# A change to a kernel

A Trainium2 kernel in raw Bass. Each change is traced through the code before it is run; then its result is given, and at the end why.

## The inputs

The reference program's inputs, by name, type and shape:

~~~text
x: float32 [64, 128, 128]
ctx_1024: float32 [64, 77, 128]
fside_Bx16xSxS2_0: float32 [64, 16, 128, 77]
mask_Bx16xSxS2_bk0: bool [64, 16, 128, 77]
mask_Bx1x1xS2_if1: int32 [64, 1, 1, 77]
L0_xattn_Wq: float32 [128, 128]
L0_xattn_bq: float32 [128]
L0_xattn_Wk: float32 [128, 128]
L0_xattn_bk: float32 [128]
L0_xattn_Wv: float32 [128, 128]
L0_xattn_bv: float32 [128]
L0_xattn_W1: float32 [512, 128]
L0_xattn_b1: float32 [512]
L0_xattn_W2: float32 [128, 512]
L0_xattn_b2: float32 [128]
L0_xattn_ln_g: float32 [128]
L0_xattn_ln_b: float32 [128]
L1_xattn_Wq: float32 [128, 128]
L1_xattn_bq: float32 [128]
L1_xattn_Wk: float32 [128, 128]
L1_xattn_bk: float32 [128]
L1_xattn_Wv: float32 [128, 128]
L1_xattn_bv: float32 [128]
L1_xattn_Wo: float32 [128, 128]
L1_xattn_bo: float32 [128]
L1_xattn_gamma: float32 [128]
L1_xattn_beta: float32 [128]
L2_xattn_wv: float32 [8, 8]
L2_xattn_wk: float32 [8, 8]
L2_xattn_wq: float32 [8, 8]
L2_xattn_w_out: float32 [128, 128]
L2_xattn_b_out: float32 [128]
L2_xattn_g1: float32 [128]
L2_xattn_beta1: float32 [128]
L2_xattn_w_ff1: float32 [128, 512]
L2_xattn_b_ff1: float32 [512]
L2_xattn_w_ff2: float32 [512, 128]
L2_xattn_b_ff2: float32 [128]
L2_xattn_g2: float32 [128]
L2_xattn_beta2: float32 [128]
L3_xattn_attn_norm_w: float32 [128]
L3_xattn_to_qkv_w: float32 [128, 3072]
L3_xattn_to_out_w: float32 [1024, 128]
L3_xattn_persist_mem: float32 [16, 16, 64]
L3_xattn_mem_pool_norm_w: float32 [128]
L3_xattn_to_mem_tokens_w: float32 [128, 128]
L3_xattn_ff_norm_w: float32 [128]
L3_xattn_ff_w1: float32 [128, 682]
L3_xattn_ff_b1: float32 [682]
L3_xattn_ff_w2: float32 [341, 128]
L3_xattn_ff_b2: float32 [128]
~~~

## The kernel

This version passes the check below. Parts that the changes do not touch are left out, as marked.

~~~python
from contextlib import ExitStack
from dataclasses import dataclass
import numpy as np
import concourse.bass as bass
from concourse import mybir
F32 = mybir.dt.float32
BF16 = mybir.dt.bfloat16
I32 = mybir.dt.int32
U8 = mybir.dt.uint8
ACT = mybir.ActivationFunctionType
ALU = mybir.AluOpType
AX = mybir.AxisListType
T = 128
D = 128
C = 77
H = 16
DH = D // H
QH = 4
NQ = H // QH
QC = QH * C
VP = 32
# ... lines 22 to 26 left out
KH = 64
HD3 = H * KH
SEG = 64
# ... lines 30 to 32 left out
HC = 4
# ... lines 34 to 50 left out
    def __init__(self, new_semaphore, name, phases, parts=1, transfers=0):
        self.parts, self.transfers = parts, transfers
        self.sems = [new_semaphore(f"{name}_{s}") for s in range(2)] if transfers else [new_semaphore(name)]
        self.before, self.total = {}, 0
# ... lines 55 to 57 left out
    def sem(self, b):
        return self.sems[b.par if self.transfers else 0]
    def count(self, phase, b, part=0):
        before = self.before[phase]
        if self.transfers:
            return (b.pair + (before // 2 + 1)) * (16 * self.transfers)
        return b.pair * (2 * self.parts) + ((b.par + before) * self.parts + part + 1)
# ... lines 65 to 73 left out
        for par in range(2):
# ... lines 75 to 79 left out
def at(ap, b, per=1):
    return ap[bass.ds((b.pair * 2 + b.par) * per, per)]
def build_layers(nc, a, out):
    NB = a["x"].shape[0]
    PAIRS = NB // 2
    GROUPS = NB // GB
    with ExitStack() as ctx:
        def sb(name, shape, dt=F32):
            return ctx.enter_context(nc.sbuf_tensor("sb_" + name, shape, dt))
        def slots(name, shape, dt=F32, n=2):
            return [sb(f"{name}{s}", shape, dt) for s in range(n)]
        def sem(name):
            return ctx.enter_context(nc.semaphore(name))
        def scratch(name, shape):
            return nc.dram_tensor("scratch_" + name, shape, F32, kind="Internal").ap()
        bank = [ctx.enter_context(nc.psum_tensor(f"bank{i}", [128, 512], F32)) for i in range(8)]
        order = ["A0", "F0", "A1", "A2", "F2", "A3", "F3"]
        source, target = {}, {}
        held = a["x"]
        for ph in order:
            source[ph] = held
            held = out if ph == order[-1] else scratch("after_" + ph, [NB, T, D])
            target[ph] = held
        vmem_dram = scratch("vmem", [NB, HD3])
        ident = sb("ident", [128, 128])
# ... lines 105 to 111 stand in the diff
        onesb = sb("onesb", [1, T], BF16)
        minus_half = sb("minus_half", [128, GB])
        ln_eps = sb("ln_eps", [128, GB])
        consts = [(ident, a["c_ident"]), (headmask, a["c_headmask"])]
        def weight(name, shape, src):
            w = sb(name, shape)
            consts.append((w, src))
            return w
        def row_everywhere(name):
            n = a[name].shape[0]
            return weight(name, [128, n], a[name].partition_broadcast(128))
        def column(name):
            return weight(name, [128, 1], a[name].rearrange("(p a) -> p a", a=1))
        cross = {}
        for ph, p in (("A0", "L0_xattn_"), ("A1", "L1_xattn_"), ("A2", "L2_xattn_")):
            w = {k: weight(p + k, [D, D], a[p + k]) for k in ("wq", "wk", "wv")}
            if ph != "A2":
                w |= {k: column(p + k) for k in ("bq", "bk")}
                w["bv"] = row_everywhere(p + "bv")
            if ph == "A0":
                w["bo"] = w["bv"]
            else:
# ... lines 134 to 141 left out
        for ph, p in (("F0", "L0_xattn_"), ("F2", "L2_xattn_")):
# ... lines 143 to 151 left out
        wout3 = weight("wout3", [128, H // 2, D], a[p + "to_out_w"].rearrange("(c p) d -> p c d", p=128))
# ... lines 153 to 157 left out
        b1g = weight("b1g", [128, 2 * NG], a[p + "ffb1"])
        w2g = weight("w2g", [128, NG, D], a[p + "ffw2"])
        b2g = row_everywhere(p + "ff_b2")
        REGION = C * D
        region = sb("region", [128, REGION])
        class Carve:
            def __init__(self):
                self.used = 0
            def __call__(self, rows, cols):
                view = region[0:rows, self.used:self.used + cols]
                self.used += cols
                assert self.used <= REGION
                return view
            def slots(self, rows, cols):
                return [self(rows, cols) for _ in range(2)]
        carve = Carve()
        x_s = slots("x", [T, D])
        ctx_s = slots("ctx", [D, C])
        side_s = carve.slots(T, H * C)
        mask_s = slots("mask", [T, H * C], U8)
        keymask_s = slots("keymask", [1, C], I32)
        keybias_s = slots("keybias", [1, C], BF16)
# ... lines 180 to 186 stand in the diff
        scored_s = carve.slots(T, QC)
        shifted_s = carve.slots(T, QC)
        p_s = carve.slots(T, QC)
        pT_s = slots("pT", [C, QH * T])
        max_s = slots("max", [T, QH])
        att_s = carve.slots(128, NQ * T)
        rden_s = slots("rden", [T, H])
        o_s = slots("o", [T, D])
        oT_s = slots("oT", [D, T])
        t_s = slots("t", [T, D])
        stats_s = slots("stats", [T, 6])
        mv_s = slots("mv", [T, 2])
        var_s = slots("var", [T, 1])
        rstd_s = slots("rstd", [T, 1])
        z_s = slots("z", [T, D])
        zg_s = slots("zg", [T, D])
        y_s = slots("y", [T, D])
# ... lines 204 to 219 left out
        sumT = sb("sumT", [D, NB])
        kmemT = sb("kmemT", [128, H // 2, NB])
        carve = Carve()
# ... lines 223 to 225 left out
        ropeC = {k: carve.slots(T, HC * 2 * KH) for k in "qk"}
        ropeS = {k: carve.slots(T, HC * 2 * KH) for k in "qk"}
        turned = {k: carve.slots(T, HC * 2 * KH) for k in "qk"}
        turnedT = {k: carve.slots(128, HC * T) for k in "qk"}
        v3_s = carve.slots(T, HC * 2 * KH)
        kpre_s = slots("kpre", [128, H // 2, 2 * PRE])
        vpre_s = slots("vpre", [128, H // 4, 4, KH])
# ... lines 233 to 244 left out
        causal32, tri32 = denseT_s[0][:, 0:QC], denseT_s[1][:, 0:HC * SEG]
# ... lines 246 to 257 left out
        mem_kv = sem("mem_kv")
        mem_kv_kept = sem("mem_kv_kept")
        mem_stored = sem("mem_stored")
        weights_scaled = sem("weights_scaled")
        zeroed = sem("zeroed")
        first_loaded = sem("first_loaded")
        presets = sem("presets")
        N_LOADS = len(consts) + 12
        def event(name, phases, parts=1, transfers=0):
            return Event(sem, name, [(ph, NB if ph[0] == "A" else GROUPS) for ph in phases], parts, transfers)
        CROSS = ["A0", "A1", "A2"]
        X_loaded = event("X_loaded", CROSS, transfers=1)
        ctx_loaded = event("ctx_loaded", CROSS, transfers=1)
        side_loaded = event("side_loaded", ["A1"], transfers=1)
        mask_loaded = event("mask_loaded", ["A1"], transfers=1)
        keymask_loaded = event("keymask_loaded", ["A2"], transfers=1)
        keybias_made = event("keybias_made", ["A2"])
        kv_made = event("kv_made", CROSS)
# ... lines 276 to 282 stand in the diff
        q_kept = event("q_kept", CROSS)
        xb_made = event("xb_made", CROSS)
        s_made = event("s_made", CROSS, parts=NQ)
        s_weighted = event("s_weighted", ["A1"], parts=NQ)
        s_masked = event("s_masked", ["A1"], parts=NQ)
        max_made = event("max_made", CROSS, parts=NQ)
        shifted = event("shifted", CROSS, parts=NQ)
        exp_made = event("exp_made", CROSS, parts=NQ)
        pT_made = event("pT_made", CROSS, parts=NQ)
        pT_kept = event("pT_kept", CROSS, parts=NQ)
        att_made = event("att_made", CROSS, parts=NQ)
        att_kept = event("att_kept", CROSS)
        back_made = event("back_made", CROSS)
        den_inverted = event("den_inverted", CROSS)
        o_made = event("o_made", CROSS)
        oT_made = event("oT_made", ["A1", "A2"])
        oT_kept = event("oT_kept", ["A1", "A2"])
        proj_made = event("proj_made", ["A1", "A2"])
        sum_made = event("sum_made", CROSS)
        stats_made = event("stats_made", CROSS)
        mv_made = event("mv_made", CROSS)
        var_made = event("var_made", CROSS)
        rstd_made = event("rstd_made", CROSS)
        z_made = event("z_made", CROSS)
        zg_made = event("zg_made", CROSS)
        y_made = event("y_made", CROSS)
        y_stored = event("y_stored", CROSS, transfers=1)
# ... lines 310 to 371 left out
        SCALE = {"A0": DH ** -0.5, "A1": DH ** -0.5, "A2": D ** -0.5}
# ... lines 373 to 379 left out
        def quarter(ap, c):
            return ap[:, c * QC:(c + 1) * QC]
        def by_head(ap):
            return ap.rearrange("p (h k) -> p h k", k=C)
        def spread(col, n):
            return col.unsqueeze(2).to_broadcast([col.shape[0], col.shape[1], n])
        def phase_before(ph):
            return order[order.index(ph) - 1] if ph != order[0] else None
        def two_before(b, c):
            return (b if c >= 2 else b + -1), (c - 2) % NQ
        def cross_sync(sp, ph):
            prev = phase_before(ph)
            def load(b):
                if (b + -2).exists or prev in cross:
                    done = ctx_summed if ph == "A0" else kv_made
                    sp.wait_ge(done.sem(b + -2), done.count(ph, b + -2))
                sp.dma_start(ctx_s[b.par][:], at(a["ctxT"], b).rearrange("b d k -> (b d) k")).then_inc(ctx_loaded.sem(b), 16)
                if prev in FFS:
                    sp.wait_ge(fy_stored, (b.pair + (fy_before[prev] + 1)) * 16)
                elif prev:
                    sp.wait_ge(y_stored.sem(b), y_stored.count(prev, b))
                if (b + -2).exists or prev in cross:
                    sp.wait_ge(xT_made.sem(b + -2), xT_made.count(ph, b + -2))
                if (b + -2).exists or prev in cross:
                    sp.wait_ge(xb_made.sem(b + -2), xb_made.count(ph, b + -2))
                sp.dma_start(x_s[b.par][:], at(source[ph], b).rearrange("b t d -> (b t) d")).then_inc(X_loaded.sem(b), 16)
                if ph == "A1":
                    if (b + -2).exists:
                        sp.wait_ge(s_weighted.sem(b + -2), s_weighted.count(ph, b + -2, NQ - 1))
                    sp.dma_start(side_s[b.par][:], at(a["side"], b).rearrange("b t n -> (b t) n")).then_inc(side_loaded.sem(b), 16)
                    if (b + -2).exists:
                        sp.wait_ge(s_masked.sem(b + -2), s_masked.count(ph, b + -2, NQ - 1))
                    sp.dma_start(mask_s[b.par][:], at(a["mask"], b).rearrange("b t n -> (b t) n")).then_inc(mask_loaded.sem(b), 16)
                if ph == "A2":
                    if (b + -2).exists:
                        sp.wait_ge(keybias_made.sem(b + -2), keybias_made.count(ph, b + -2))
                    sp.dma_start(keymask_s[b.par][:], at(a["keymask"], b)).then_inc(keymask_loaded.sem(b), 16)
            def step(b, has):
                if has(2):
                    load(b + 2)
                if ph == "A0":
                    load_rest(sp, b)
                if has(-2):
                    sp.wait_ge(y_made.sem(b + -2), y_made.count(ph, b + -2))
                    sp.dma_start(at(target[ph], b + -2).rearrange("b t d -> (b t) d"), y_s[(b + -2).par][:]).then_inc(y_stored.sem(b + -2), 16)
            return NB, step
        def cross_tensor(pe, ph):
            w = cross[ph]
            def project_context(b):
                if (b + -1).exists:
                    pe.wait_ge(k_kept.sem(b + -1), k_kept.count(ph, b + -1))
                    pe.wait_ge(v_kept.sem(b + -1), v_kept.count(ph, b + -1))
                pe.wait_ge(ctx_loaded.sem(b), ctx_loaded.count(ph, b))
                nc.tensor.matmul(kv_bank[:, K_COL:K_COL + C], w["wk"][:], ctx_s[b.par][:], start=True, stop=True)
                nc.tensor.matmul(kv_bank[0:C, V_COL:V_COL + D], ctx_s[b.par][:], w["wv"][:], start=True, stop=True).then_inc(kv_made.sem(b), 1)
            def transpose_x(b):
                pe.wait_ge(X_loaded.sem(b), X_loaded.count(ph, b))
                if (b + -1).exists:
                    pe.wait_ge(q_kept.sem(b + -1), q_kept.count(ph, b + -1))
                nc.tensor.transpose(x_bank[:, 0:T], x_s[b.par][:], ident[:]).then_inc(xT_made.sem(b), 1)
            def project_queries(b):
# ... lines 441 to 448 stand in the diff
                done = s_weighted if ph == "A1" else shifted
                old, old_c = two_before(b, c)
# ... lines 451 to 463 stand in the diff
                if old.exists:
                    pe.wait_ge(pT_kept.sem(old), pT_kept.count(ph, old, old_c))
                for h in range(QH):
                    mm = nc.tensor.transpose(pT_bank[c % 2][0:C, h * T:(h + 1) * T], p_s[c % 2][:, h * C:(h + 1) * C], ident[:])
                mm.then_inc(pT_made.sem(b), 1)
            def attend(b, c):
                pe.wait_ge(pT_kept.sem(b), pT_kept.count(ph, b, c))
                if c == 0:
                    pe.wait_ge(v_kept.sem(b), v_kept.count(ph, b))
                    if (b + -1).exists:
                        pe.wait_ge(att_kept.sem(b + -1), att_kept.count(ph, b + -1))
                for h in range(QH):
                    head = c * QH + h
                    mm = nc.tensor.matmul(att_bank[VP * h:VP * h + VP, c * T:(c + 1) * T],
                                          v_s[b.par][:, head * VP:(head + 1) * VP], pT_s[c % 2][:, h * T:(h + 1) * T],
                                          start=True, stop=True)
                mm.then_inc(att_made.sem(b), 1)
            def back(b):
# ... lines 482 to 485 left out
                for c in range(NQ):
                    mm = nc.tensor.transpose(out_bank[:, c * T:(c + 1) * T], att_s[b.par][:, c * T:(c + 1) * T], ident[:])
                mm.then_inc(back_made.sem(b), 1)
# ... lines 489 to 525 left out
                    attend(b, 2)
                if has(-1) and ph != "A0":
                    project_out(b + -1)
            drive(pe, NB, step, reach=2)
        def cross_scalar(act, ph):
            w = cross[ph]
            def exps(b, c):
                act.wait_ge(shifted.sem(b), shifted.count(ph, b, c))
                old, old_c = two_before(b, c)
                if old.exists:
                    act.wait_ge(pT_made.sem(old), pT_made.count(ph, old, old_c))
                nc.scalar.activation(p_s[c % 2][:], shifted_s[c % 2][:], ACT.Exp, scale=SCALE[ph]).then_inc(exp_made.sem(b), 1)
            def keep_pT(b, c):
                act.wait_ge(pT_made.sem(b), pT_made.count(ph, b, c))
                old, old_c = two_before(b, c)
                if old.exists:
                    act.wait_ge(att_made.sem(old), att_made.count(ph, old, old_c))
                nc.scalar.activation(pT_s[c % 2][:], pT_bank[c % 2][0:C, :], ACT.Copy).then_inc(pT_kept.sem(b), 1)
# ... lines 544 to 550 stand in the diff
                else:
                    nc.scalar.activation(kT_s[b.par][:], src, ACT.Identity, bias=w["bk"][:, 0:1]).then_inc(k_kept.sem(b), 1)
            def keep_xT(b):
                act.wait_ge(xT_made.sem(b), xT_made.count(ph, b))
                if (b + -2).exists:
                    act.wait_ge(q_made.sem(b + -2), q_made.count(ph, b + -2))
                nc.scalar.activation(xT_s[b.par][:], x_bank[:, 0:T], ACT.Copy).then_inc(xT_kept.sem(b), 1)
            def keep_q(b):
                act.wait_ge(q_made.sem(b), q_made.count(ph, b))
                if (b + -2).exists:
                    act.wait_ge(s_made.sem(b + -2), s_made.count(ph, b + -2, NQ - 1))
                if ph == "A2":
                    nc.scalar.activation(qT_s[b.par][:], x_bank[:, Q_COL:Q_COL + T], ACT.Copy).then_inc(q_kept.sem(b), 1)
                else:
                    nc.scalar.activation(qT_s[b.par][:], x_bank[:, Q_COL:Q_COL + T], ACT.Identity, bias=w["bq"][:, 0:1]).then_inc(q_kept.sem(b), 1)
            def keep_att(b):
                act.wait_ge(att_made.sem(b), att_made.count(ph, b, NQ - 1))
                if (b + -2).exists:
# ... lines 569 to 600 left out
        def cross_vector(dve, ph):
            w = cross[ph]
            def shift(b, c):
                dve.wait_ge(s_made.sem(b), s_made.count(ph, b, c))
                src = by_head(scores_bank[c % 2][:, 0:QC])
# ... lines 606 to 610 left out
                nc.vector.tensor_tensor(by_head(shifted_s[c % 2][:]), src, spread(max_s[c % 2][:], C), ALU.subtract)\
                    .then_inc(shifted.sem(b), 1)
            def weigh(b, c):
                dve.wait_ge(s_made.sem(b), s_made.count(ph, b, c))
# ... lines 615 to 617 left out
                nc.vector.tensor_tensor(prod_s[c % 2][:], scores_bank[c % 2][:, 0:QC], quarter(side_s[b.par], c), ALU.mult)\
                    .then_inc(s_weighted.sem(b), 1)
            def mask(b, c):
# ... lines 621 to 624 left out
                nc.vector.scalar_tensor_tensor(scored_s[c % 2][:], quarter(mask_s[b.par], c), MASKED, prod_s[c % 2][:],
                                               ALU.mult, ALU.add).then_inc(s_masked.sem(b), 1)
            def peak(b, c):
                dve.wait_ge(s_masked.sem(b), s_masked.count(ph, b, c))
                nc.vector.tensor_reduce(max_s[c % 2][:], by_head(scored_s[c % 2][:]), AX.X, ALU.max).then_inc(max_made.sem(b), 1)
            def scored(b, c, has_this, has_before):
                if ph != "A1":
# ... lines 632 to 636 left out
                if has_before:
                    peak(b if c else b + -1, (c - 1) % NQ)
                if has_this:
                    mask(b, c)
            def keep_v(b):
                dve.wait_ge(kv_made.sem(b), kv_made.count(ph, b))
                dve.wait_ge(k_kept.sem(b), k_kept.count(ph, b))
                if (b + -2).exists:
                    dve.wait_ge(att_made.sem(b + -2), att_made.count(ph, b + -2, NQ - 1))
                dst = v_s[b.par][:].rearrange("p (h v) -> p h v", v=VP)[:, :, 0:DH]
                src = kv_bank[0:C, V_COL:V_COL + D].rearrange("p (h v) -> p h v", v=DH)
                if ph != "A1":
                    nc.vector.tensor_copy(dst, src).then_inc(v_kept.sem(b), 1)
                    if ph == "A0":
                        nc.vector.tensor_reduce(sumT[:, bass.ds(b.pair * 2 + b.par, 1)], ctx_s[b.par][:], AX.X, ALU.add).then_inc(ctx_summed.sem(b), 1)
                else:
                    nc.vector.tensor_tensor(dst, src, w["bv"][0:C, :].rearrange("p (h v) -> p h v", v=DH), ALU.add).then_inc(v_kept.sem(b), 1)
            def key_bias(b):
                dve.wait_ge(keymask_loaded.sem(b), keymask_loaded.count(ph, b))
                if (b + -2).exists:
                    dve.wait_ge(s_made.sem(b + -2), s_made.count(ph, b + -2, NQ - 1))
                nc.vector.tensor_scalar(keybias_s[b.par][:], keymask_s[b.par][:], 0, -1.0e20, ALU.is_equal, ALU.mult)\
# ... lines 659 to 664 left out
            def normalise(b):
                dve.wait_ge(back_made.sem(b), back_made.count(ph, b))
                raw = out_bank[:].rearrange("p (h v) -> p h v", v=VP)
                nc.vector.reciprocal(rden_s[b.par][:].unsqueeze(2), raw[:, :, DH:DH + 1]).then_inc(den_inverted.sem(b), 1)
# ... lines 669 to 675 left out
                nc.vector.tensor_tensor(o_s[b.par][:].rearrange("p (h v) -> p h v", v=DH), raw[:, :, 0:DH],
                                        spread(rden_s[b.par][:], DH), ALU.mult).then_inc(o_made.sem(b), 1)
# ... lines 678 to 692 left out
            def centre(b):
# ... lines 694 to 696 left out
                nc.vector.tensor_scalar(z_s[b.par][:], t_s[b.par][:], mv_s[b.par][:, 0:1], rstd_s[b.par][:, 0:1],
                                        ALU.subtract, ALU.mult).then_inc(z_made.sem(b), 1)
            def affine(b):
                dve.wait_ge(z_made.sem(b), z_made.count(ph, b))
                nc.vector.tensor_tensor(zg_s[b.par][:], z_s[b.par][:], w["ln_g"][:], ALU.mult).then_inc(zg_made.sem(b), 1)
# ... lines 702 to 705 left out
            def step(b, has):
                if has(-2):
                    sums(b + -2)
                if has(0) and ph == "A1":
                    residual(b)
                scored(b, 3, has(0), has(0))
                if has(-2):
                    aggregate(b + -2)
                scored(b + 1, 0, has(1), has(0))
                if has(1):
                    keep_v(b + 1)
                if has(-1):
                    normalise(b + -1)
                scored(b + 1, 1, has(1), has(1))
                if has(-2):
                    centre(b + -2)
                if has(2) and ph == "A2":
                    key_bias(b + 2)
                scored(b + 1, 2, has(1), has(1))
                if has(-2) and ph == "A1":
                    affine(b + -2)
# ... lines 727 to 738 stand in the diff
                if old.exists:
                    pool.wait_ge(exp_made.sem(old), exp_made.count(ph, old, old_c))
                nc.gpsimd.tensor_tensor(by_head(shifted_s[c % 2][:]), by_head(scored_s[c % 2][:]), spread(max_s[c % 2][:], C), ALU.subtract)\
                    .then_inc(shifted.sem(b), 1)
            def residual(b):
                pool.wait_ge(X_loaded.sem(b), X_loaded.count(ph, b))
                if (b + -2).exists:
                    pool.wait_ge(sum_made.sem(b + -2), sum_made.count(ph, b + -2))
                nc.gpsimd.tensor_tensor(xb_s[b.par][:], x_s[b.par][:], w["bo"][:], ALU.add).then_inc(xb_made.sem(b), 1)
            def rstd(b):
                pool.wait_ge(mv_made.sem(b), mv_made.count(ph, b))
                nc.gpsimd.tensor_tensor(var_s[b.par][:], mv_s[b.par][:, 1:2], ln_eps[:, 0:1], ALU.add).then_inc(var_made.sem(b), 1)
                pool.wait_ge(var_made.sem(b), var_made.count(ph, b))
                if (b + -2).exists:
                    pool.wait_ge(z_made.sem(b + -2), z_made.count(ph, b + -2))
                nc.gpsimd.tensor_tensor(rstd_s[b.par][:], var_s[b.par][:], minus_half[:, 0:1], ALU.pow).then_inc(rstd_made.sem(b), 1)
            def affine(b):
                pool.wait_ge(z_made.sem(b), z_made.count(ph, b))
                nc.gpsimd.tensor_tensor(zg_s[b.par][:], z_s[b.par][:], w["ln_g"][:], ALU.mult).then_inc(zg_made.sem(b), 1)
                pool.wait_ge(zg_made.sem(b), zg_made.count(ph, b))
                if (b + -2).exists:
                    pool.wait_ge(y_stored.sem(b + -2), y_stored.count(ph, b + -2))
                nc.gpsimd.tensor_tensor(y_s[b.par][:], zg_s[b.par][:], w["ln_b"][:], ALU.add).then_inc(y_made.sem(b), 1)
            def step(b, has):
                weighted = ph == "A1"
                if has(0):
                    if weighted:
# ... lines 766 to 789 stand in the diff
        fh_bank = bank[2:6]
        fo_bank = bank[6:8]
        def chunks(ph):
            return 2 * NG if ph == "F3" else NF
        def chunk_before(ph, g, j, n):
            j -= n
            return (g, j) if j >= 0 else (g + -1, j + chunks(ph))
        def chunk_bank(ph, g, j):
            return fh_bank[(chunks(ph) * g.par + j) % 4][:, 0:FT]
        def pair_of(ap, g):
            return at(ap, g, GB).rearrange("b t d -> t b d")
        def ff_sync(sp, ph):
            late = 2 if ph == "F2" else 1
            taken = fz_made[ph] if ph == "F3" else fxT_made[ph]
            def step(g, has):
                if has(2):
                    n = g + 2
                    if (n + -2).exists:
# ... lines 808 to 821 left out
        def ff_tensor(pe, ph):
# ... lines 823 to 830 left out
            def transpose_x(g):
                if (g + -2).exists:
                    pe.wait_ge(fxT_kept.sem(g + -2), fxT_kept.count(ph, g + -2))
                for k in range(GB):
# ... lines 835 to 840 left out
                    mm = nc.tensor.transpose(fx_bank[g.par][:, k * T:(k + 1) * T], src, ident[:])
                mm.then_inc(fxT_made[ph].sem(g), 1)
# ... lines 843 to 851 left out
            def down(g):
# ... lines 853 to 856 left out
                for k in range(GB):
                    for f in range(len(last)):
                        mm = nc.tensor.matmul(fo_bank[g.par][:, k * D:(k + 1) * D], fh_s[g.par][:, f, k * T:(k + 1) * T],
                                              w2[:, f, :], start=(f == 0), stop=(f == len(last) - 1))
                mm.then_inc(fo_made.sem(g), 1)
# ... lines 862 to 869 left out
        def ff_scalar(act, ph):
# ... lines 871 to 876 left out
            def activate(g):
                for j in range(0, chunks(ph), 2 if ph == "F3" else 1):
                    act.wait_ge(made.sem(g), made.count(ph, g, j))
                    src = chunk_bank(ph, g, j)
                    if ph == "F3":
                        if (g + -2).exists:
                            act.wait_ge(gated_kept.sem(g + -2), gated_kept.count(ph, g + -2, j // 2))
                        nc.scalar.activation(fsilu_s[g.par][:, j // 2, :], src, ACT.Silu, bias=b1g[:, NG + j // 2:NG + j // 2 + 1])\
                            .then_inc(silu_kept.sem(g), 1)
                    else:
                        if (g + -2).exists:
                            act.wait_ge(fo_made.sem(g + -2), fo_made.count(ph, g + -2))
                        nc.scalar.activation(fh_s[g.par][:, j, :], src, ACT.Gelu if ph == "F0" else ACT.Relu,
                                             bias=ffw[ph]["b1"][:, j:j + 1]).then_inc(hidden_kept.sem(g), 1)
# ... lines 891 to 896 left out
        def ff_vector(dve, ph):
            def squares(g):
# ... lines 899 to 901 left out
                for k in range(GB):
                    nc.vector.tensor_tensor_reduce(fsq_s[k][:], fx_s[g.par][:, k, :], fx_s[g.par][:, k, :], 1.0 / D, RMS_EPS, ALU.mult, ALU.add,
                                                   fvar_s[g.par][:, k:k + 1]).then_inc(fstats_made.sem(g), 1)
            def norm(g):
# ... lines 906 to 908 left out
                nc.vector.tensor_tensor(fz_s[g.par][:], fx_s[g.par][:], spread(frstd_s[g.par][:], D), ALU.mult).then_inc(fz_made[ph].sem(g), 1)
            def gate(g):
                for f in range(NG):
# ... lines 912 to 915 left out
                    nc.vector.scalar_tensor_tensor(fh_s[g.par][:, f, :], chunk_bank(ph, g, 2 * f + 1), b1g[:, f:f + 1],
                                                   fsilu_s[g.par][:, f, :], ALU.add, ALU.mult).then_inc(gated_kept.sem(g), 1)
# ... lines 918 to 928 left out
            def layernorm(g):
# ... lines 930 to 946 left out
                nc.vector.tensor_tensor(fz_s[g.par][:], fc_s[g.par][:], spread(frstd_s[g.par][:], D), ALU.mult).then_inc(fz_made[ph].sem(g), 1)
# ... lines 948 to 962 left out
        def ff_gpsimd(pool, ph):
            b2 = b2g if ph == "F3" else ffw[ph]["b2"]
            def every(row):
                return row[:].unsqueeze(1).to_broadcast([T, GB, D])
# ... lines 967 to 980 left out
            def affine(g):
                pool.wait_ge(fz_made[ph].sem(g), fz_made[ph].count(ph, g))
                nc.gpsimd.tensor_tensor(fn_s[g.par][:], fz_s[g.par][:], every(ffw[ph]["g"]), ALU.mult).then_inc(fzg_made.sem(g), 1)
# ... lines 984 to 1004 left out
        def self_sync(sp):
            def tokens(ap, b):
                return at(ap, b).rearrange("b t d -> (b t) d")
            def step(b, has):
# ... lines 1009 to 1014 left out
                if has(1):
# ... lines 1016 to 1018 left out
                    mem = at(vmem_dram, n).rearrange("b (g k d) -> (b k) g d", k=4, d=KH)
                    for k in range(4):
                        sp.dma_start(vpre_s[n.par][PRE * k:PRE * k + NM, :, k, :],
                                     mem[k:k + 1].to_broadcast([NM, H // 4, KH])).then_inc(vpre_loaded.sem(n), 16)
# ... lines 1023 to 1029 left out
        def self_tensor(pe):
# ... lines 1031 to 1056 left out
            def turn(b, what, h):
# ... lines 1058 to 1061 left out
                for c in range(HC):
                    mm = nc.tensor.transpose(turn3["qk".index(what)][:, c * T:(c + 1) * T], turned[what][h][:, c * 128:(c + 1) * 128], ident[:])
                mm.then_inc(dst_done.sem(b), 1)
            def scores(b, h):
# ... lines 1066 to 1069 left out
                for s_bank in (s_even, s_odd):
                    nc.tensor.matmul(s_bank[:, 0:LOC], identb[:], tri[:], start=True, stop=False, skip_group_check=True)
# ... lines 1072 to 1079 left out
                for c in range(HC):
                    for r, s_bank in enumerate((s_even, s_odd)):
                        rows = slice(r * KH, (r + 1) * KH)
                        for g in range(T // SEG):
                            own = slice(c * T + g * SEG, c * T + (g + 1) * SEG)
                            mm = nc.tensor.matmul(s_bank[g * SEG:(g + 1) * SEG, c * SEG:(c + 1) * SEG], qT[rows, own], kT[rows, own],
                                                  start=False, stop=(c == HC - 1), skip_group_check=True)
                mm.then_inc(s3_made.sem(b), 1)
            def transpose_p(b, h, more):
# ... lines 1089 to 1091 left out
                for r in range(2):
# ... lines 1093 to 1095 left out
                    for c in range(HC):
                        n = r * HC + c
                        mm = nc.tensor.transpose(turn3[r][:, c * T:(c + 1) * T], dense_s[h][:, n * T:(n + 1) * T], ident[:])
                    mm.then_inc(pT3_made.sem(b), 1)
                if follows:
                    pe.wait_ge(v3_kept.sem(after), v3_kept.count(ph3, after, 1 - h))
                for n in range(2):
                    mm = nc.tensor.transpose(v_bank[:, n * T:(n + 1) * T], pp_s[h][:, n * 128:(n + 1) * 128], ident[:])
                mm.then_inc(pT3_made.sem(b), 1)
            def attend(b, h):
# ... lines 1106 to 1116 left out
                for c in range(HC):
                    for r in range(2):
                        n = r * HC + c
                        mm = nc.tensor.matmul(att3[r * KH:(r + 1) * KH, c * T:(c + 1) * T], v3_s[h][:, (2 * c + r) * KH:(2 * c + r + 1) * KH],
                                              denseT_s[h][:, n * T:(n + 1) * T], start=False, stop=True, skip_group_check=True)
                mm.then_inc(att3_made.sem(b), 1)
            def project_out(b, more):
# ... lines 1124 to 1126 left out
                for c in range(H // 2):
                    mm = nc.tensor.matmul(k_bank[:, 0:D], att3_s[c // HC][:, (c % HC) * T:(c % HC + 1) * T], wout3[:, c, :],
                                          start=(c == 0), stop=(c == H // 2 - 1))
                mm.then_inc(proj3_made.sem(b), 1)
# ... lines 1131 to 1228 left out
        def spread_segment(engine, h, g):
            rows = slice(g * SEG, (g + 1) * SEG)
            return engine.tensor_tensor(by_half(dense_s[h][rows, :], T)[:, :, g * SEG:(g + 1) * SEG], by_half(l_s[h][rows, :], SEG),
                                        spread(r_all[h][rows, :], SEG), ALU.mult)
        def spread_prefix(engine, h, r):
            pre_r = lambda ap: ap.rearrange("p (c r k) -> p r c k", r=2, k=PRE)[:, r]
            return engine.tensor_tensor(pre_r(pp_s[h][:]), pre_r(lp_s[h][:]), spread(r_all[h][:, r * HC:(r + 1) * HC], PRE), ALU.mult)
        def self_vector(dve):
            def rope(b, what, h):
# ... lines 1238 to 1242 left out
                nc.vector.tensor_tensor(by_half(ropeC[what][h][:], KH), by_half(src, KH),
                                        cos[:].unsqueeze(1).to_broadcast([T, 2 * HC, KH]), ALU.mult)
# ... lines 1245 to 1247 left out
                for k in range(2):
                    ins = nc.vector.tensor_tensor(swapped[:, :, :, k], pairs[:, :, :, 1 - k],
                                                  factor[:, :, k].unsqueeze(1).to_broadcast([T, 2 * HC, KH // 2]), ALU.mult)
# ... lines 1251 to 1256 left out
            def shift(b, h):
# ... lines 1258 to 1268 left out
                for r, s_bank in enumerate((s_even, s_odd)):
                    nc.vector.tensor_tensor(by_half(l_s[h][:, r * LOC:(r + 1) * LOC], SEG), by_half(s_bank[:, 0:LOC], SEG),
                                            spread(m_all[h][:, r * HC:(r + 1) * HC], SEG), ALU.subtract)
                for r in range(2):
                    pre_r = lambda ap: ap.rearrange("p (c r k) -> p r c k", r=2, k=PRE)[:, r]
                    ins = nc.vector.tensor_tensor(pre_r(lp_s[h][:]), pre_r(prefix), spread(m_all[h][:, r * HC:(r + 1) * HC], PRE), ALU.subtract)
# ... lines 1275 to 1291 left out
            def squares(b):
# ... lines 1293 to 1295 left out
                nc.vector.tensor_tensor_reduce(sq_s[b.par][:], x_s[b.par][:], x_s[b.par][:], 1.0 / D, RMS_EPS, ALU.mult, ALU.add,
                                               var_s[b.par][:]).then_inc(sq_made.sem(b), 1)
            def norm(b):
# ... lines 1299 to 1301 left out
                nc.vector.tensor_scalar(xn_s[b.par][:], x_s[b.par][:], rstd_s[b.par][:, 0:1], None, ALU.mult).then_inc(xn_made.sem(b), 1)
# ... lines 1303 to 1329 left out
        def self_gpsimd(pool):
# ... lines 1331 to 1347 left out
            def prefix_keys(b):
                if (b + -2).exists:
                    pool.wait_ge(s3_made.sem(b + -2), s3_made.count(ph3, b + -2, 1))
                mem = kmemT[:, :, bass.ds(b.pair * 2 + b.par, 1)].unsqueeze(2).to_broadcast([128, H // 2, 2, NM])
                own = halfmask[:].unsqueeze(1).unsqueeze(3).to_broadcast([128, H // 2, 2, NM])
                nc.gpsimd.tensor_tensor(kpre_s[b.par][:].rearrange("p c (r k) -> p c r k", r=2)[:, :, :, 0:NM], mem, own, ALU.mult)\
# ... lines 1354 to 1368 left out
        poolT = sb("poolT", [D, NB])
        memT = sb("memT", [D, NB])
        vmem_sb = sb("vmem", [NB, HD3])
# ... lines 1372 to 1374 left out
        rest = [(dst[:], src) for dst, src in consts]
# ... lines 1376 to 1382 left out
        def load_rest(sp, b):
# ... lines 1384 to 1386 left out
            if 0 <= n < PORTIONS:
                for dst, src in rest[n * portion:(n + 1) * portion]:
                    sp.dma_start(dst, src).then_inc(loaded, 16)
# ... lines 1390 to 1392 left out
        def pool_vector(dve):
            dve.wait_ge(sums_turned, 1)
            nc.vector.tensor_scalar(mean[:], turn_bank[0:NB, 0:D], 1.0 / C, None, ALU.mult).then_inc(pool_step, 1)
            dve.wait_ge(pool_step, 1)
            nc.vector.tensor_tensor_reduce(square[:], mean[:], mean[:], 1.0, 0.0, ALU.mult, ALU.add, pool_var[0][:]).then_inc(pool_step, 1)
            dve.wait_ge(pool_step, 4)
            nc.vector.tensor_scalar(normed[:], mean[:], pool_var[2][:, 0:1], None, ALU.mult).then_inc(pool_step, 1)
            dve.wait_ge(pool_step, 5)
            nc.vector.tensor_tensor(scaled[:], normed[:], pool_norm[0:NB, :], ALU.mult).then_inc(pool_step, 1)
        def pool_gpsimd(pool):
            pool.wait_ge(pool_step, 2)
            nc.gpsimd.tensor_scalar(pool_var[1][:], pool_var[0][:], 1.0 / D, RMS_EPS, ALU.mult, ALU.add).then_inc(pool_step, 1)
            pool.wait_ge(pool_step, 3)
            nc.gpsimd.tensor_tensor(pool_var[2][:], pool_var[1][:], minus_half[0:NB, 0:1], ALU.pow).then_inc(pool_step, 1)
        def memory_tensor(pe):
# ... lines 1408 to 1412 left out
            for c in range(H // 2):
                nc.tensor.matmul(bank[2][:, c * NB:(c + 1) * NB], wqkv[:, HD3 + c * 128:HD3 + (c + 1) * 128], memT[:], start=True, stop=True)
            for n in range(2):
                mm = nc.tensor.matmul(bank[3 + n][0:NB, :], memT[:], wqkv[:, 2 * HD3 + n * 512:2 * HD3 + (n + 1) * 512], start=True, stop=True)
            mm.then_inc(mem_kv, 1)
            pe.wait_ge(mem_kv_kept, 3)
        def memory_scalar(act):
# ... lines 1420 to 1424 left out
            nc.scalar.activation(kmemT[:].rearrange("p c b -> p (c b)"), bank[2][:, 0:H // 2 * NB], ACT.Copy).then_inc(mem_kv_kept, 1)
# ... lines 1426 to 1431 left out
        def scale_weights(dve):
            dve.wait_ge(mem_kv, 1)
            nc.vector.tensor_scalar(wqkv[:], wqkv[:], attn_norm[:, 0:1], None, ALU.mult).then_inc(weights_scaled, 1)
            nc.vector.tensor_scalar(w1g[:], w1g[:], ff_norm[:, 0:1], None, ALU.mult).then_inc(weights_scaled, 1)
# ... lines 1436 to 1451 left out
        def _(sp):
            for dst, src in first_loads:
                sp.dma_start(dst[:], src).then_inc(first_loaded, 16)
# ... lines 1455 to 1470 left out
        def _(pe):
# ... lines 1472 to 1478 left out
            phases(pe, cross_tensor, ff_tensor, self_tensor,
                   {"F0": rest_loaded, "A1": turn_sums, "A2": memory_tensor, "A3": before_self})
# ... lines 1481 to 1485 left out
        def _(dve):
# ... lines 1487 to 1489 left out
            for s in range(2):
                nc.vector.memset(v_s[s][:].rearrange("p (h v) -> p h v", v=VP)[:, :, DH:DH + 1], 1.0).then_inc(zeroed, 1)
            nc.vector.memset(onesb[:], 1.0).then_inc(zeroed, 1)
# ... lines 1493 to 1500 left out
            nc.vector.tensor_copy(identb[:], ident[:]).then_inc(masks_made, 1)
            nc.vector.tensor_copy(causal[:], causal32).then_inc(masks_made, 1)
# ... lines 1503 to 1506 left out
            phases(dve, cross_vector, ff_vector, self_vector, {"F0": before_ff, "A1": pool_vector, "F2": scale_weights})
        @block.gpsimd
        def _(pool):
            pool.wait_ge(first_loaded, N_FIRST)
            pool.wait_ge(zeroed, N_ZERO)
            phases(pool, cross_gpsimd, ff_gpsimd, self_gpsimd, {"F0": rest_loaded, "A1": pool_gpsimd})
def lay_out(i):
    f = lambda x: np.ascontiguousarray(np.asarray(x))
    NB = i["x"].shape[0]
    a = {"x": f(i["x"])}
    a["ctxT"] = f(np.transpose(i["ctx_1024"], (0, 2, 1)))
    a["side"] = f(np.transpose(i["fside_Bx16xSxS2_0"], (0, 2, 1, 3))).reshape(NB, T, H * C)
    a["mask"] = f(np.transpose(i["mask_Bx16xSxS2_bk0"], (0, 2, 1, 3))).reshape(NB, T, H * C)
    a["keymask"] = f(i["mask_Bx1x1xS2_if1"]).reshape(NB, C)
    for p in ("L0_xattn_", "L1_xattn_"):
        for k in "qkv":
            a[f"{p}w{k}"] = f(np.transpose(i[f"{p}W{k}"]))
# ... lines 1524 to 1526 left out
    a[p + "ffw1"] = f(np.transpose(i[p + "W1"]))
    a[p + "ffb1"] = f(np.transpose(np.reshape(i[p + "b1"], (NF, 128))))
    a[p + "ffw2"] = f(np.transpose(np.reshape(np.transpose(i[p + "W2"]), (NF, 128, D)), (1, 0, 2)))
    a[p + "ffb2"] = f(i[p + "b2"])
    p = "L1_xattn_"
    a[p + "wo"], a[p + "bo"] = f(np.transpose(i[p + "Wo"])), f(i[p + "bo"])
    a[p + "ln_g"], a[p + "ln_b"] = f(i[p + "gamma"]), f(i[p + "beta"])
    p = "L2_xattn_"
    for k in "qkv":
        w = np.zeros((D, D), np.float32)
        for h in range(H):
            w[h * DH:(h + 1) * DH, h * DH:(h + 1) * DH] = i[f"{p}w{k}"]
# ... lines 1539 to 1542 left out
    a[p + "ffb1"] = f(np.transpose(np.reshape(i[p + "b_ff1"], (NF, 128))))
    a[p + "ffw2"] = f(np.transpose(np.reshape(i[p + "w_ff2"], (NF, 128, D)), (1, 0, 2)))
    a[p + "ffb2"] = f(i[p + "b_ff2"])
    a[p + "g2"], a[p + "beta2"] = f(i[p + "g2"]), f(i[p + "beta2"])
    p = "L3_xattn_"
    for k in ("attn_norm_w", "to_qkv_w", "to_out_w", "mem_pool_norm_w", "to_mem_tokens_w", "ff_norm_w", "ff_b2"):
        a[p + k] = f(i[p + k])
    w1, b1, w2 = (np.asarray(i[p + k]) for k in ("ff_w1", "ff_b1", "ff_w2"))
    pw1 = np.zeros((D, 2, NG * 128), np.float32)
    pw1[:, 0, :DG], pw1[:, 1, :DG] = w1[:, :DG], w1[:, DG:]
    a[p + "ffw1"] = pw1.reshape(D, 2 * NG * 128)
    pb1 = np.zeros((2, NG * 128), np.float32)
    pb1[0, :DG], pb1[1, :DG] = b1[:DG], b1[DG:]
    a[p + "ffb1"] = f(np.transpose(pb1.reshape(2 * NG, 128)))
    pw2 = np.zeros((NG * 128, D), np.float32)
    pw2[:DG] = w2
    a[p + "ffw2"] = f(np.transpose(pw2.reshape(NG, 128, D), (1, 0, 2)))
    pm = np.asarray(i[p + "persist_mem"])
    a["persistT"] = f(np.transpose(pm.reshape(H // 2, 2, NPM, KH), (1, 3, 0, 2)))
    a["persist"] = f(np.transpose(pm.reshape(H // 4, 4, NPM, KH), (1, 2, 0, 3)))
    a["c_ident"] = np.eye(128, dtype=np.float32)
    later = np.arange(C)[None, :] > np.arange(T)[:, None]
# ... lines 1565 to 1571 stand in the diff
    a["c_cos"] = np.cos(angle).astype(np.float32)
    a["c_sin"] = (np.sin(angle) * np.tile([-1.0, 1.0], KH // 2)[None, :]).astype(np.float32)
    return a
def kernel(**inputs):
    import concourse.bacc as bacc
    from concourse.bass_utils import run_bass_kernel_spmd
    nc = bacc.Bacc("TRN2", target_bir_lowering=False, num_devices=1)
    arrays = {"in_" + k: v for k, v in lay_out(inputs).items()}
    aps = {k[3:]: nc.dram_tensor(k, v.shape, mybir.dt.from_np(v.dtype), kind="ExternalInput").ap() for k, v in arrays.items()}
    out = nc.dram_tensor("out", inputs["x"].shape, F32, kind="ExternalOutput").ap()
    build_layers(nc, aps, out)
    return run_bass_kernel_spmd(nc, [arrays], core_ids=[0]).results[0]["out"]
~~~

## The check

Each version is built for the chip and then run in the instruction-level simulator with its race detector on. The run must end, and the outputs must be finite and agree with the reference within bounds. A version can fail by a data race, a semaphore race, a deadlock, NaN or inf, wrong values, a read of memory that it has not written, or a refusal by the build. The simulator fills memory that was never written with NaN and refuses most reads of bytes that still belong to an earlier tile. The race detector takes semaphore waits and drains, with what follows from them, as order. Queue order serves between TensorE's matmuls and transposes, except in the row-tile case below; on another engine it does not order a compute instruction's write after an earlier compute instruction's read, whatever the distance. It also counts as data races, when nothing orders them, two engines on one PSUM bank and 32-partition quadrant, reads included; two matmuls from different row tiles of one tiling mode into one bank and quadrant; and two Pool instructions in which different Q7 cores both read or both write the same 16 partitions, the cores being counted from each operand's start partition. A wait on an engine's compute instruction covers its earlier compute instructions. Most reads of SBUF or PSUM bytes last written under another tensor's name are refused, padding included.

## Change 1, to the kernel above

~~~diff
--- before.py
+++ after.py
@@ -105,7 +105,7 @@
         identb = sb("identb", [128, 128], BF16)
         causal = sb("causal", [T, QC], BF16)
         tri = sb("tri", [T, HC * SEG], BF16)
-        headmask = sb("headmask", [D, H])
+        headmask = sb("headmask", [D, QH])
         halfmask = sb("halfmask", [D, 2])
         cos = sb("cos", [T, KH])
         sin = sb("sin", [T, KH])
@@ -180,7 +180,7 @@
         xT_s = slots("xT", [D, T])
         qT_s = slots("qT", [D, T])
         kT_s = slots("kT", [D, C])
-        kblk_s = carve.slots(D, H * C)
+        kblk_s = carve.slots(D, QC)
         v_s = slots("v", [C, H * VP])
         xb_s = slots("xb", [T, D])
         prod_s = carve.slots(T, QC)
@@ -276,7 +276,7 @@
         ctx_summed = event("ctx_summed", ["A0"])
         k_kept = event("k_kept", CROSS)
         v_kept = event("v_kept", CROSS)
-        kblk_made = event("kblk_made", CROSS, parts=NQ)
+        kblk_made = event("kblk_made", CROSS)
         xT_made = event("xT_made", CROSS)
         xT_kept = event("xT_kept", CROSS)
         q_made = event("q_made", CROSS)
@@ -441,8 +441,8 @@
                 pe.wait_ge(xT_kept.sem(b), xT_kept.count(ph, b))
                 nc.tensor.matmul(x_bank[:, Q_COL:Q_COL + T], w["wq"][:], xT_s[b.par][:], start=True, stop=True).then_inc(q_made.sem(b), 1)
             def scores(b, c):
-                pe.wait_ge(kblk_made.sem(b), kblk_made.count(ph, b, c))
                 if c == 0:
+                    pe.wait_ge(kblk_made.sem(b), kblk_made.count(ph, b))
                     pe.wait_ge(q_kept.sem(b), q_kept.count(ph, b))
                     if ph == "A2":
                         pe.wait_ge(keybias_made.sem(b), keybias_made.count(ph, b))
@@ -451,13 +451,13 @@
                 if old.exists:
                     pe.wait_ge(done.sem(old), done.count(ph, old, old_c))
                 dst = scores_bank[c % 2][:, 0:QC]
-                mm = nc.tensor.matmul(dst, qT_s[b.par][:], quarter(kblk_s[b.par], c), start=True, stop=(ph == "A1"))
                 if ph == "A0":
-                    mm = nc.tensor.matmul(dst, identb[:], causal[:], start=False, stop=True)
+                    nc.tensor.matmul(dst, identb[:], causal[:], start=True, stop=False)
                 if ph == "A2":
                     bias = keybias_s[b.par][0:1, :].unsqueeze(1).to_broadcast([1, QH, C])
-                    mm = nc.tensor.matmul(dst, onesb[0:1, :], bias, start=False, stop=True)
-                mm.then_inc(s_made.sem(b), 1)
+                    nc.tensor.matmul(dst, onesb[0:1, :], bias, start=True, stop=False)
+                rows = slice(c * QH * DH, (c + 1) * QH * DH)
+                nc.tensor.matmul(dst, qT_s[b.par][rows, :], kblk_s[b.par][rows, :], start=(ph == "A1"), stop=True).then_inc(s_made.sem(b), 1)
             def transpose_p(b, c):
                 pe.wait_ge(exp_made.sem(b), exp_made.count(ph, b, c))
                 old, old_c = two_before(b, c)
@@ -544,7 +544,7 @@
             def keep_k(b):
                 act.wait_ge(kv_made.sem(b), kv_made.count(ph, b))
                 if (b + -2).exists:
-                    act.wait_ge(kblk_made.sem(b + -2), kblk_made.count(ph, b + -2, NQ - 1))
+                    act.wait_ge(kblk_made.sem(b + -2), kblk_made.count(ph, b + -2))
                 src = kv_bank[:, K_COL:K_COL + C]
                 if ph == "A2":
                     nc.scalar.activation(kT_s[b.par][:], src, ACT.Copy).then_inc(k_kept.sem(b), 1)
@@ -727,12 +727,12 @@
             drive(dve, NB, step, reach=2)
         def cross_gpsimd(pool, ph):
             w = cross[ph]
-            def block_keys(b, c):
+            def block_keys(b):
                 pool.wait_ge(k_kept.sem(b), k_kept.count(ph, b))
                 if (b + -2).exists:
-                    pool.wait_ge(s_made.sem(b + -2), s_made.count(ph, b + -2, c))
-                nc.gpsimd.tensor_tensor(by_head(quarter(kblk_s[b.par], c)), kT_s[b.par][:].unsqueeze(1).to_broadcast([D, QH, C]),
-                                        spread(headmask[:, c * QH:(c + 1) * QH], C), ALU.mult).then_inc(kblk_made.sem(b), 1)
+                    pool.wait_ge(s_made.sem(b + -2), s_made.count(ph, b + -2, NQ - 1))
+                nc.gpsimd.tensor_tensor(by_head(kblk_s[b.par][:]), kT_s[b.par][:].unsqueeze(1).to_broadcast([D, QH, C]),
+                                        spread(headmask[:], C), ALU.mult).then_inc(kblk_made.sem(b), 1)
             def shift(b, c):
                 pool.wait_ge(max_made.sem(b), max_made.count(ph, b, c))
                 old, old_c = two_before(b, c)
@@ -766,24 +766,18 @@
                         shift(b, 3)
                     else:
                         residual(b)
-                if has(1):
-                    block_keys(b + 1, 2)
                 if has(-2):
                     rstd(b + -2)
                 if has(1) and weighted:
                     shift(b + 1, 0)
-                if has(1):
-                    block_keys(b + 1, 3)
                 if has(-2) and not weighted:
                     affine(b + -2)
                 if has(1) and weighted:
                     shift(b + 1, 1)
                 if has(2):
-                    block_keys(b + 2, 0)
+                    block_keys(b + 2)
                 if has(1) and weighted:
                     shift(b + 1, 2)
-                if has(2):
-                    block_keys(b + 2, 1)
             drive(pool, NB, step, reach=2)
         FT = GB * T
         fx_bank = bank[0:2]
@@ -1565,7 +1559,7 @@
     a["c_causal"] = np.tile(np.where(later, -1.0e9, 0.0), (1, QH)).astype(np.float32)
     later = np.arange(SEG)[None, :] > (np.arange(T) % SEG)[:, None]
     a["c_tri"] = np.tile(np.where(later, -1.0e30, 0.0), (1, HC)).astype(np.float32)
-    a["c_headmask"] = (np.arange(D)[:, None] // DH == np.arange(H)[None, :]).astype(np.float32)
+    a["c_headmask"] = (np.arange(D)[:, None] // DH % QH == np.arange(QH)[None, :]).astype(np.float32)
     a["c_halfmask"] = (np.arange(128)[:, None] // KH == np.arange(2)[None, :]).astype(np.float32)
     inv = (np.float32(1.0) / np.float32(10000.0) ** (np.arange(0, KH, 2, dtype=np.float32) / np.float32(KH))).astype(np.float32)
     angle = np.repeat(np.arange(T, dtype=np.float32)[:, None] * inv[None, :], 2, axis=-1)
~~~

### Trace

1. The hunks, in order.
   - `headmask` shrinks from [D, 16] to [D, 4].
   - `kblk_s` shrinks from 1232 to 616 columns per slot inside `region`.
   - `kblk_made` loses `parts=NQ`.
   - `scores`: the `kblk_made` wait moves under `c == 0`. The bias matmul comes first with `start=True`. The key matmul contracts over rows 32c..32c+31 only and is always last. Touches `scores_bank[c % 2]`, `qT_s`, `kblk_s`.
   - `keep_k`: the wait loses its part index.
   - `block_keys(b)`: one Pool op per batch, waiting for `s_made` part 3 of b-2.
   - Pool `step`: four calls become one, `block_keys(b + 2)`.
   - `c_headmask` becomes `row // 8 % 4 == column`.

2. Values of the new mask. DH = 8 and QH = 4, so quarter c owns rows 32c..32c+31. Row 32c + 8h + i gives `row // DH % QH` = h, so column block h of `kblk_s` holds the keys of head 4c+h on those rows and zero on the other 24 rows. For c = 3, h = 2, rows 112..119 carry head 14. The old 128-row product added only zeros from the other rows. The sum is the same, and `rows` slices both operands alike. The source array [128, 4] matches `headmask` [D, QH]. `spread(headmask[:], C)` is [128, 4, 77], matching the output. This closes.

3. Bias order. In A0 the -1e9 or 0 is written first and the score is added to it; in fp32 this is the same two-term sum. In A2 the -1e20 or 0 comes first, likewise. In A1 `start=(ph == "A1")` is True on the only matmul. In A0 and A2 the first matmul covers all 308 columns and 128 partitions with `start=True`, so the second accumulates where the bits are set. 308 fp32 values are 1232 bytes, within one 2 KiB bank. Flags are sound.

4. Space in `region`. The first carve was 2464 + 2464 + 4·616·2/2 pairs. That expression is malformed, so it is counted again in the next step.

5. Correction: `side_s` 2·1232 = 2464 and the old `kblk_s` 2464. The names `prod_s`, `scored_s`, `shifted_s` and `p_s` have two slots of 308 each, so 616 per name and 2464 in all. `att_s` is 1024. The old total is 8416; the new one is 2464 + 2·308 + 2464 + 1024. QC = 4·77 = 308, so a `kblk_s` slot is 308 columns, not the 616 of step 1, and the new total is 6568 of 9856. The views stay disjoint and inside `region`. The printed second carve is not moved. Lines 223-225 and 233-244, which place `denseT_s`, are left out, so no conclusion is drawn on it.

6. Semaphore counts. With `parts=1`, batch 0 counts before+1 and batch 1 before+2, matching one increment per `block_keys`. `scores(b, 0)` waits for that. c = 1, 2, 3 follow on the same queue, after the same wait. `keep_k` waits for the single instruction that reads all of `kT_s` of b-2. Every printed user of the event is converted.

7. Does Pool overwrite `kblk_s` while TensorE reads it? `block_keys(b)` waits for `s_made.count(ph, b + -2, NQ - 1)`, the last of four key matmuls from that slot; a wait on an instruction covers its earlier ones. At a phase start no b-2 exists, but `k_kept(0)` follows `kv_made(0)`, whose matmul sits behind the earlier phase's scores on TensorE. The Trainium skill states that matmuls complete in program order ("TensorE: Matmul & The Clock Gate"). Closed.

8. Can the longer wait deadlock? First trip: step -2 makes batch 0 and step -1 makes batch 1, with no old batch. At step 0, `block_keys(2)` needs `s_made` of (0, 3). That score needs bank 1 released by `done` of (0, 1), which DVE produces (`shifted` in A0 and A2, `s_weighted` in A1). In A1 Pool has just passed `shift(1, 1)`, whose peak follows quarter (0, 3), so the wait is already met. In A0 and A2 Pool has already issued `residual(0)`, `rstd(-2)` and `affine(-2)` where they exist, and DVE's `centre` needs nothing later from Pool. A middle trip b = 6 makes keys 8, needed by `scores(8, 0)` two steps on. The last two trips have no `has(2)`. No cycle appears in the printed lines; the left-out TensorE step body cannot be traced.

9. Operand legality. The key matmul has stationary `qT_s[b.par][rows, :]`, K = 32, M = 128, and moving `kblk_s[b.par][rows, :]`, 308 columns. Both start at partition 0, 32, 64 or 96, the permitted row-tile starts. Both are fp32. Output partitions 0..127 start at 0. Legal.

10. Do the new row tiles collide between quarters? Quarters 0 and 2 both write bank `scores_bank[0]`, from row tiles 0 and 2. `scores(b, 2)` waits for `done` of (b, 0), which follows `s_made` of (b, 0). Quarters 1 and 3 are ordered the same way, and quarter 0 of the next batch waits for (b, 2). All closed by `pe.wait_ge(done.sem(old), ...)`.

11. Do the two matmuls inside one quarter collide? In A0 the first is `identb[:]` by `causal[:]`, K = 128, the whole-array row mode; the second is K = 32. These are different tiling modes, so the check's row-tile rule for one mode does not name them and queue order serves. In A1 there is one matmul only.

12. In A2 the first is `nc.tensor.matmul(dst, onesb[0:1, :], bias, start=True, stop=False)`: K = 1 at partition 0, M = 128. One row fits the smallest row tile, 32 rows, so this is row tile 0 of the 32-row mode with all columns. The second, for c = 1, reads rows 32..63: K = 32, M = 128, row tile 1 of the same 32-row mode. Both write `scores_bank[1][:, 0:308]`, all four quadrants. For c = 2 and c = 3 the tiles are 2 and 3 against 0. Only c = 0 stays in row tile 0. Before the change the partner of the K = 1 matmul had K = 128, another mode.

13. Is there an order between them? The `keybias_made`, `kblk_made`, `q_kept` and `done` waits all stand before the bias matmul. It carries no increment, since only the key matmul has `.then_inc(s_made.sem(b), 1)`, and no wait lies between. The Trainium skill ("PSUM — Partial Sum Buffer") warns that two TensorE writes from different row tiles of one mode into one bank and quadrant raise the collision error or give silently wrong sums, and leaves the synchronisation to software. The check exempts exactly this case from queue order. The suspicion stands for every batch of A2 at c = 1, 2, 3.

14. Weighing: masks, flags, counts, buffer reuse and Pool order close. The remaining fault is the unordered pair in A2, first at batch 0, quarter 1, present on every schedule. A0, F0 and A1 come earlier and show no fault in the printed lines. The residual doubt is whether a K = 1 operand is classed as a 32-row tile. The forecast is a data race on a PSUM bank between the bias matmul and the key matmul.

Verdict before the run: it fails with a data race (chance of passing: 17 in 100).

### Result

The version failed with a data race.

~~~text
PsumBankConflict: PSUM bank conflict (core 0): PE WRITE(bank1) and the earlier PE WRITE(bank1) both use PSUM bank 1, partitions 0-31, and nothing orders them: the earlier instruction is PE instruction #6484 and engine PE is only synchronized with PE instructions through #6481. PSUM collision: two Tensor Engine matmuls from different row tiles (stationary operands at SBUF partitions 0 and 32, tiling mode 32x128) write the same PSUM bank quadrant (partitions 0-127 and 0-127) without ordering. The PE array runs different row tiles of one tiling mode concurrently; on trn2 this is NRT error 1004 (PSUM_COLLISION) at 4 or more fp32 columns per matmul and silently wrong sums at 1-2 columns.
Prior Instruction I-2604 :  PE Matmult out=[dt.float32@bank1_set:[[512, 128], [1, 308]]] in=[dt.bfloat16@sb_keybias0_set:[[77, 1], [0, 4], [1, 77]], dt.bfloat16@sb_onesb_set:[[128, 1], [1, 128]]] start_tensor_calc=True stop_tensor_calc=False tile_size=(32, 128) tile_position=(0, 0) 
Current Instruction I-2605 :  PE Matmult out=[dt.float32@bank1_set:[[512, 128], [1, 308]]] in=[dt.float32@sb_region_set+317856:[[9856, 32], [1, 308]], dt.float32@sb_qT0_set+4096:[[128, 32], [1, 128]]] start_tensor_calc=False stop_tensor_calc=True tile_size=(32, 128) tile_position=(32, 0)  update:S[s_made]++1
~~~

## Trying a fix

Steps 12 and 13 found it: I-2604, `onesb` by `keybias`, sits at tile position (0, 0); I-2605, rows 32..63 of `qT_s`, at (32, 0), both 32x128 on bank 1. The bias needs a 128-row contraction, as A0's `identb` gives.

~~~diff
--- before.py
+++ after.py
@@ -176,6 +176,6 @@
         side_s = carve.slots(T, H * C)
         mask_s = slots("mask", [T, H * C], U8)
-        keymask_s = slots("keymask", [1, C], I32)
-        keybias_s = slots("keybias", [1, C], BF16)
+        keymask_s = slots("keymask", [T, C], I32)
+        keybias_s = slots("keybias", [T, C], BF16)
         xT_s = slots("xT", [D, T])
         qT_s = slots("qT", [D, T])
@@ -414,5 +414,5 @@
                     if (b + -2).exists:
                         sp.wait_ge(keybias_made.sem(b + -2), keybias_made.count(ph, b + -2))
-                    sp.dma_start(keymask_s[b.par][:], at(a["keymask"], b)).then_inc(keymask_loaded.sem(b), 16)
+                    sp.dma_start(keymask_s[b.par][:], at(a["keymask"], b).to_broadcast([T, C])).then_inc(keymask_loaded.sem(b), 16)
             def step(b, has):
                 if has(2):
@@ -455,6 +455,6 @@
                     nc.tensor.matmul(dst, identb[:], causal[:], start=True, stop=False)
                 if ph == "A2":
-                    bias = keybias_s[b.par][0:1, :].unsqueeze(1).to_broadcast([1, QH, C])
-                    nc.tensor.matmul(dst, onesb[0:1, :], bias, start=True, stop=False)
+                    bias = keybias_s[b.par][:].unsqueeze(1).to_broadcast([T, QH, C])
+                    nc.tensor.matmul(dst, identb[:], bias, start=True, stop=False)
                 rows = slice(c * QH * DH, (c + 1) * QH * DH)
                 nc.tensor.matmul(dst, qT_s[b.par][rows, :], kblk_s[b.par][rows, :], start=(ph == "A1"), stop=True).then_inc(s_made.sem(b), 1)
~~~

With K = 128 the bias matmul leaves the 32-row mode, so queue order serves before every key matmul, as in A0. Each row of the identity picks one copy of the same bias, so values stay. Counts are unchanged, and one-row tensors already reserved these bytes on all partitions. The main new risk is the broadcast load, whose form `vpre_s` already uses; a left-out use of either tensor or a later hidden fault is less likely. Chance of passing: 88 in 100.

The patched version passed the check.

The pass confirms that the pair was the fault and that the full-height load and bias agree in the simulator; the patched version was not run on a chip. It cures the fault without an added wait and keeps the change. "The bias needs a 128-row contraction" is too strong: a shared row tile or a wait would also serve. The one-row bias matmul and one-row mask load are given up, and no printed matmul reads `onesb` now.

## Why change 1 failed

The deciding rule is in the check and in the Trainium skill's page "PSUM — Partial Sum Buffer": queue order does not serve between two TensorE writes from different row tiles of one tiling mode into one bank and quadrant. Before the change the key matmul contracted over all 128 rows, another mode than its one-row partner. A chip would be harmed too: the page reports error 1004 at 4 or more fp32 columns. The failing version was not run on one.

The trace in hindsight. Steps 12 and 13 decided it. The message settles the doubt left in step 14: the K = 1 matmul does count as a 32-row tile.

Step 1 is false in "from 1232 to 616 columns per slot": QC = 308, as step 5 corrects. Step 4's "4·616·2/2 pairs" is withdrawn there too; four names of 616 make 2464. Step 8 is false in "needed by `scores(8, 0)` two steps on": DVE's `scored(b + 1, 0, ...)` takes that score in its step 7, one after 6. The deadlock argument of step 8 rested partly on the left-out TensorE step, as it says. The patched version's pass supports it in the simulator.

To carry over. When a matmul's contraction is cut to a slice of the rows, here 32, check every other matmul written to the same PSUM bank and quadrant with no wait between: a K = 1 operand at partition 0 is a 32-row tile too. Two such matmuls must use the same row tile, run in different tiling modes or be ordered by a wait or an explicit drain.
